# A change to a kernel

A Trainium2 kernel in raw Bass. Each change is traced through the code before it is run; then its result is given, and at the end why.

## The inputs

From the reference program:

~~~python
kernel_name = 'mk_adaln_d2_jaxref_r8_31ac50'
~~~

The reference program's inputs, by name, type and shape:

~~~text
L0_attn_q: float32 [8, 256, 128]
L0_attn_W_query: float32 [16, 128, 8]
L0_attn_W_key: float32 [16, 128, 8]
L0_attn_W_val: float32 [16, 128, 8]
L0_attn_W_out: float32 [16, 8, 128]
L0_ffn_gate_w: float32 [32, 128]
L0_ffn_expert_gate: float32 [32, 64, 128]
L0_ffn_expert_up: float32 [32, 64, 128]
L0_ffn_expert_down: float32 [32, 128, 64]
L0_ffn_shared_gate_w: float32 [64, 128]
L0_ffn_shared_up_w: float32 [64, 128]
L0_ffn_shared_down_w: float32 [128, 64]
L0_c: float32 [8, 128]
L0_wmod: float32 [128, 768]
L1_attn_Wqkv: float32 [128, 384]
L1_attn_bqkv: float32 [384]
L1_attn_Wln: float32 [128, 128]
L1_attn_bln: float32 [128]
L1_ffn_gamma_x: float32 [128]
L1_ffn_gamma_slot: float32 [128]
L1_ffn_slot_embeds: float32 [8, 64, 128]
L1_ffn_w1: float32 [128, 512]
L1_ffn_w2: float32 [512, 128]
L1_c: float32 [8, 128]
L1_wmod: float32 [128, 768]
~~~

## The kernel

This version passes the check below. Parts that the changes do not touch are left out, as marked.

~~~python
# ... lines 1 to 3 stand in the diff
from concourse import mybir
F32 = mybir.dt.float32
F32R = mybir.dt.float32r
ALU = mybir.AluOpType
ACT = mybir.ActivationFunctionType
AX = mybir.AxisListType
P = 128
B, S, D = 8, 256, 128
TB = S // P
TILES = B * TB
# ... lines 14 to 21 stand in the diff
TOPK, GROUPS, TOPG = 8, 8, 4
EPG = E // GROUPS
# ... lines 24 to 28 left out
HC = HID // P
LN_EPS = 1e-5
# ... lines 31 to 37 stand in the diff
    nc.vector.drain()
    for t in range(len(x_tiles)):
        nc.vector.bn_aggr(N["mv"][:, t, :], N["stats"][:, t, :]).then_inc(s[name + "_mv"], 1)
# ... lines 41 to 51 left out
def network(nc, A, out):
    with ExitStack() as ctx:
        def sb(name, shape, dt=F32):
            return ctx.enter_context(nc.sbuf_tensor(name, shape, dt))
        def sems(prefix, names, own=ctx):
# ... lines 57 to 60 left out
        T = {}
        T["x"] = sb("x", [P, TILES, D])
        T["ident"] = sb("ident", [P, P])
        T["ones"] = sb("ones", [P, P])
        T["ones_r"] = sb("ones_r", [P, P], F32R)
        T["mod"] = sb("mod", [P, 4, 3, B])
# ... lines 67 to 73 stand in the diff
        T["wv"] = sb("wv", [P, H, DK])
        T["raw"] = sb("raw", [P, B, P])
        T["wo_b"] = sb("wo_b", [P, B, D])
        T["wqk_hi"] = sb("wqk_hi", [P, 2, P], F32R)
        T["wqk_lo"] = sb("wqk_lo", [P, 2, P], F32R)
# ... lines 79 to 84 left out
        T["wqkv"] = sb("wqkv", [P, 3 * D])
# ... lines 86 to 94 left out
        T["se_hi"] = sb("se_hi", [P, SLOTS], F32R)
        T["se_lo"] = sb("se_lo", [P, SLOTS], F32R)
# ... lines 97 to 107 stand in the diff
        slots(nc, T, out, sems)
def raw_weights(T, last=None):
    return [T["wln_b"][:, :, :], T["raw"][:, :, :], T["gb"][:, :, :], last]
def prepare(nc, T, A, loads, sems):
    with ExitStack() as own:
        def tmp(name, shape, dt=F32):
            return own.enter_context(nc.sbuf_tensor("p_" + name, shape, dt))
        c = tmp("c", [B, 2, P])
        cs = tmp("cs", [B, 2, P])
        ct = tmp("ct", [P, 2, B])
# ... lines 118 to 123 stand in the diff
        mag = tmp("mag", [P, 4, B])
# ... lines 125 to 131 stand in the diff
            def _(sp):
                sp.dma_start(c[:, 0, :], A["L0_c"]).then_inc(s["small"], 16)
# ... lines 134 to 145 left out
            def _(pool):
# ... lines 147 to 154 left out
                for w in (T["gu_hi"], T["gu_lo"]):
# ... lines 156 to 183 stand in the diff
                mod_ps = ps[1][:, 0:12 * B].rearrange("p (a k b) -> p a k b", a=4, k=3)
                nc.vector.tensor_copy(raw[:, :, :], mod_ps[:, :, 2, :]).then_inc(s["raw"], 1)
# ... lines 186 to 196 left out
                nc.vector.tensor_copy(T["g_rows"][:, :], ps[2][0:4 * B, 0:D]).then_inc(s["g_rows"], 1)
# ... lines 198 to 203 left out
                    last = nc.tensor.transpose(ps[0][:, l * B:(l + 1) * B], cs[:, l, :], T["ident"][0:B, 0:B])
# ... lines 205 to 212 left out
                nc.tensor.transpose(ps[2][0:4 * B, 0:D], gates[:, :, :].rearrange("p a b -> p (a b)"), T["ident"][:, :]).then_inc(s["g_ps"], 1)
def need(eng, sem, n):
    if not isinstance(n, int) or n > 0:
        eng.wait_ge(sem, n)
def at(i, n=1):
    return slice(i, i + n) if isinstance(i, int) else bass.ds(i, n)
def attention(nc, T, A, loads, gate_rows, stacks, sems):
    with ExitStack() as own:
        def tmp(name, shape, dt=F32):
            return own.enter_context(nc.sbuf_tensor("a_" + name, shape, dt))
        N, h0 = T["norm"], T["norm"]["h0"]
        ht = tmp("ht", [P, 2, S])
        ht_hi = tmp("ht_hi", [P, S], F32R)
# ... lines 226 to 239 stand in the diff
        shg = tmp("shg", [I, D])
# ... lines 241 to 244 left out
        wmean = tmp("wmean", [P, 2, 2])
# ... lines 246 to 252 stand in the diff
        sn = tmp("sn", [P, SC])
        snm = tmp("snm", [P, SC])
        sr = tmp("sr", [P, SC])
        ring = [own.enter_context(nc.psum_tensor(f"a_ring{i}", [P, 2, S], F32)) for i in range(2)]
        st = [own.enter_context(nc.psum_tensor(f"a_st{i}", [P, 2, S], F32)) for i in range(2)]
        u = own.enter_context(nc.psum_tensor("a_u", [P, 2, S], F32))
        qk = own.enter_context(nc.psum_tensor("a_qk", [P, 2, S], F32))
# ... lines 260 to 278 stand in the diff
            return [(w[:, k, 4 * r:4 * r + 4, :] if k < 2 else w[:, 4 * r:4 * r + 4, :]).rearrange("p a b -> p (a b)") for w in both]
# ... lines 280 to 291 left out
        with nc.Block() as block:
            @block.gpsimd
            def _(pool):
                def low(b, par):
                    pool.wait_ge(s["ht_hi"], b + 1)
# ... lines 297 to 308 stand in the diff
                                        ALU.mult).then_inc(later["wo_b"], 1)
# ... lines 310 to 315 left out
                nc.gpsimd.tensor_tensor(sn[:, :], ss[:, :], T["half"][:, 0:SC], ALU.pow).then_inc(later["sn"], 1)
                norm_pool_rstd(nc, pool, s, "f", TB * SB, T, N, 1)
# ... lines 318 to 353 stand in the diff
                                     ).then_inc(loads["up1"], 16)
# ... lines 355 to 357 left out
                        sp.dma_start(T["raw"][:, :, :].rearrange("d p (e i) -> d (p e) i", e=2),
# ... lines 359 to 381 stand in the diff
                sp.dma_start(T["wln"][:, :], A["L1_attn_Wln"]).then_inc(loads["rows"], 16)
                sp.dma_start(T["bln"][:, :], A["L1_attn_bln"].rearrange("(a n) -> a n", a=1)).then_inc(loads["rows"], 16)
# ... lines 384 to 392 left out
            def _(dve):
                def tiles(b):
                    return [T["x"][:, at(TB * b + t), :].rearrange("p a d -> p (a d)") for t in range(TB)]
                def low(b):
                    dve.wait_ge(s["qk_hi"], b + 1)
                    need(dve, s["stack_out"], STACK_OUT * b)
# ... lines 399 to 422 stand in the diff
                def residual(b):
                    dve.wait_ge(s["xo"], b + 1)
                    xb = T["x"][:, at(TB * b, TB), :].rearrange("p a d -> p (a d)")
                    nc.vector.tensor_tensor(xb, xb, mb[:, 0:S], ALU.add).then_inc(s["x1"], 1)
                def late(n):
                    if 1 <= n <= 12:
                        hi, lo = weight_rows(n - 1)
# ... lines 430 to 475 left out
                def window(b, par, inner=False):
# ... lines 477 to 479 left out
                    for k, (g, qt, ip) in enumerate(STEPS):
                        if isinstance(b, int) and b == B and k in (3, 6):
                            first = [T["x"][:, t, :] for t in range(TB * SB)]
                            if k == 3:
                                dve.wait_ge(s["x1"], SB)
                                norm_vector_stats(nc, dve, s, "f", first, N, 1)
# ... lines 486 to 523 stand in the diff
                def modulated(b, par):
                    act.wait_ge(s["ht_ps"], b + 1)
                    need(act, s["v_ps"], b - 1)
                    need(act, s["qk_ps"], b)
                    nc.scalar.activation(ht[:, par, :], ma[:, 0:S], ACT.Identity, scale=T["mod"][:, L0A, 1, at(b)],
                                         bias=T["mod"][:, L0A, 0, at(b)]).then_inc(s["ht"], 1)
                    act.wait_ge(s["ht"], b + 1)
                    nc.scalar.activation(ht_hi[:, :], ht[:, par, :], ACT.Copy).then_inc(s["ht_hi"], 1)
                def high(b):
# ... lines 533 to 542 stand in the diff
                    if k % HB == 0:
                        need(act, s["pv"], HG * b + g - 1)
                    nc.scalar.activation(pt[:, g % 2, nt, 2 * ip:2 * ip + 2, :], st[k % 2][:, :, :], ACT.Exp,
                                         scale=ATTN_SCALE).then_inc(s["pt"], 1)
                def products(b, half):
# ... lines 548 to 554 stand in the diff
                        nc.scalar.activation(weight_rows(n - 1)[0], ring[(n - 1) % 2][:, :, :].rearrange("p a n -> p (a n)"),
                                             ACT.Copy).then_inc(later["hi"], 1)
                    if n == 13:
                        src = ring[0][:, :, :].rearrange("p a n -> p (a n)")
# ... lines 559 to 562 left out
                        nc.scalar.activation(T["gate_t"][:, :], src[:, 2 * I + P:2 * I + P + E], ACT.Copy).then_inc(later["sh"], 1)
# ... lines 564 to 588 stand in the diff
                high(0)
# ... lines 590 to 597 left out
            def _(pe):
# ... lines 599 to 604 left out
                        last = nc.tensor.transpose(ma[:, t * P:(t + 1) * P], h0[:, t, :], T["ident"][:, :])
                    last.then_inc(s["ht_ps"], 1)
                def values(b, par):
                    need(pe, s["mt"], 2 * b)
                    if isinstance(b, int) and b == 0:
                        pe.wait_ge(s["ht"], 2)
                    for t in range(TB):
                        last = nc.tensor.matmul(ma[:, S + t * P:S + (t + 1) * P], ht[:, par, t * P:(t + 1) * P],
                                                T["wv"][:, :, :].rearrange("p h k -> p (h k)"), start=True, stop=True)
                    last.then_inc(s["v_ps"], 1)
                def project(b):
                    pe.wait_ge(s["ht_lo"], b + 1)
                    need(pe, s["qk_lo"], b)
                    for kind in range(2):
                        dst = qk[:, kind, :]
                        nc.tensor.matmul(dst, T["wqk_hi"][:, kind, :], ht_hi[:, :], start=True, stop=False)
                        nc.tensor.matmul(dst, T["wqk_hi"][:, kind, :], ht_lo[:, :], start=False, stop=False)
                        last = nc.tensor.matmul(dst, T["wqk_lo"][:, kind, :], ht_hi[:, :], start=False, stop=True)
# ... lines 623 to 636 stand in the diff
                        pe.wait_ge(s["v"], b + 1)
                    elif nxt2:
# ... lines 639 to 666 stand in the diff
                        pe.wait_ge(s["us"], 2 * (b + 1))
# ... lines 668 to 675 stand in the diff
                    for t in range(TB):
                        last = nc.tensor.transpose(mb[:, t * P:(t + 1) * P], o[:, t, :, :].rearrange("p h k -> p (h k)"), T["ident"][:, :])
                    last.then_inc(s["ot_ps"], 1)
                def project_out(b):
                    pe.wait_ge(s["ots"], b + 1)
                    w = T["wo_b"][:, at(b), :].rearrange("p a e -> p (a e)")
                    for t in range(TB):
                        last = nc.tensor.matmul(mb[:, t * P:(t + 1) * P], ots[:, t * P:(t + 1) * P], w, start=True, stop=True)
                    last.then_inc(s["xo"], 1)
# ... lines 685 to 698 left out
                            last = nc.tensor.transpose(bank(n % 2)[:, q * P:(q + 1) * P], src, T["ident"][:, :])
# ... lines 700 to 702 left out
                        nc.tensor.transpose(bank(0)[:, 0:I], shg[:, :], T["ident"][0:I, 0:I])
                        nc.tensor.transpose(bank(0)[:, I:2 * I], shu[:, :], T["ident"][0:I, 0:I])
                        nc.tensor.transpose(bank(0)[0:I, 2 * I:2 * I + P], shd[:, :], T["ident"][:, :])
                        nc.tensor.transpose(bank(0)[:, 2 * I + P:2 * I + P + E], gw[:, :], T["ident"][0:E, 0:E]).then_inc(later["sh_ps"], 1)
# ... lines 707 to 710 left out
                            last = nc.tensor.transpose(bank(1)[:, k * P:(k + 1) * P], slot[:, k, :], T["ident"][:, :])
                        last.then_inc(later["slot_ps"], 1)
                def window(b, par, inner=False):
                    front, back, tail, nxt, nxt2 = parts(b, inner)
# ... lines 715 to 747 stand in the diff
                project(0)
                transposed(1)
                windows(pe, window)
def experts(nc, T, A, loads, sems):
    with ExitStack() as own:
        def tmp(name, shape, dt=F32):
            return own.enter_context(nc.sbuf_tensor("e_" + name, shape, dt))
# ... lines 755 to 758 left out
        SU, AW, HL = AHEAD + 1, 3, 4
        N, h0 = T["norm"], T["norm"]["h0"]
        h2_hi = tmp("h2_hi", [P, 2, N2], F32R)
        h2_lo = tmp("h2_lo", [P, 2, N2], F32R)
        ht = tmp("ht", [P, N2])
# ... lines 764 to 786 left out
        g_ps = [own.enter_context(nc.psum_tensor(f"e_g{i}", [P, N2], F32)) for i in range(2)]
        u_ps = [own.enter_context(nc.psum_tensor(f"e_u{i}", [P, N2], F32)) for i in range(2)]
        w_ps = [own.enter_context(nc.psum_tensor(f"e_w{i}", [P, N2], F32)) for i in range(2)]
        y_ps = own.enter_context(nc.psum_tensor("e_y", [P, N2], F32))
# ... lines 791 to 813 left out
                def low(n):
                    pool.wait_ge(s["aw_hi"], n + 1)
                    need(pool, s["down"], n - HL + 1)
                    nc.gpsimd.tensor_tensor(aw_lo[:, n % HL, :], aw[:, n % AW, :], aw_hi[:, n % HL, :].bitcast(F32),
                                            ALU.subtract).then_inc(s["aw_lo"], 1)
# ... lines 819 to 983 left out
                            last = nc.tensor.transpose(o_ps[:, t * P:(t + 1) * P], h0[:, t, :], T["ident"][:, :])
# ... lines 985 to 1025 left out
                def output(q):
                    pe.wait_ge(s["yts"], SB * (q + 1))
                    need(pe, s["ct"], min(q + 2, STEPS))
                    for t in range(NT):
                        last = nc.tensor.transpose(o_ps[:, t * P:(t + 1) * P], yts[:, t * P:(t + 1) * P], T["ident"][:, :])
                    last.then_inc(s["o"], 1)
# ... lines 1032 to 1049 left out
def linear_attention(nc, T, gate_rows, sems):
    with ExitStack() as own:
        def tmp(name, shape, dt=F32):
            return own.enter_context(nc.sbuf_tensor("l_" + name, shape, dt))
# ... lines 1054 to 1056 left out
        N, h0 = T["norm"], T["norm"]["h0"]
# ... lines 1058 to 1067 left out
        ht = tmp("ht", [P, N2])
# ... lines 1069 to 1091 left out
        ht_ps = own.enter_context(nc.psum_tensor("l_ht_ps", [P, N2], F32))
# ... lines 1093 to 1115 left out
                        nc.gpsimd.tensor_tensor(knr[:, :], kn[:, :], T["half"][:, 0:SB], ALU.pow).then_inc(s["knr"], 1)
# ... lines 1117 to 1120 left out
                        nc.gpsimd.tensor_tensor(nq[:, :], n2[:, :], T["half"][:, 0:NT], ALU.pow).then_inc(s["nq"], 1)
# ... lines 1122 to 1163 left out
                def shifted(q):
                    dve.wait_ge(s["bln"], q + 1)
                    xq = T["x"][:, NT * q:NT * (q + 1), :]
                    nc.vector.tensor_tensor(xq, xq, ka_ps[:, :, D:2 * D], ALU.add).then_inc(s["xa"], 1)
# ... lines 1168 to 1263 left out
                        last = nc.tensor.transpose(ht_ps[:, t * P:(t + 1) * P], h0[:, t, :], T["ident"][:, :])
# ... lines 1265 to 1268 left out
                    nc.tensor.matmul(q_ps[:, :], T["wqkv"][:, 0:D], ht[:, :], start=True, stop=True).then_inc(s["q_ps"], 1)
# ... lines 1270 to 1317 left out
                nc.tensor.transpose(m_ps[:, 0:D], T["wqkv"][:, 2 * D:3 * D], T["ident"][:, :])
# ... lines 1319 to 1334 left out
def slots(nc, T, out, sems):
    with ExitStack() as own:
        def tmp(name, shape, dt=F32):
            return own.enter_context(nc.sbuf_tensor("s_" + name, shape, dt))
        N, h0 = T["norm"], T["norm"]["h0"]
        ht = tmp("ht", [P, S])
# ... lines 1341 to 1365 left out
        ma = own.enter_context(nc.psum_tensor("s_ma", [P, 512], F32))
        pc = own.enter_context(nc.psum_tensor("s_c", [P, 2, 512], F32))
        mb = own.enter_context(nc.psum_tensor("s_mb", [P, 512], F32))
# ... lines 1369 to 1391 left out
                    nc.gpsimd.tensor_tensor(norm[:, :], ssum[:, :], T["half"][:, 0:TB], ALU.pow).then_inc(s["norm"], 1)
# ... lines 1393 to 1406 left out
                def tiles(b):
                    if isinstance(b, int):
                        return [T["x"][:, TB * b + t, :] for t in range(TB)]
                    return [T["x"][:, bass.ds(TB * b + t, 1), :].rearrange("p a d -> p (a d)") for t in range(TB)]
# ... lines 1411 to 1417 left out
                        nc.vector.tensor_scalar(norm_m[:, :], norm[:, :], 1e-12, None, ALU.max).then_inc(s["nm"], 1)
# ... lines 1419 to 1464 left out
                            nc.vector.tensor_scalar(d_tok[:, t, :], T["ident"][:, :], m_tok[:, t:t + 1], -1.0,
                                                    ALU.mult, ALU.mult).then_inc(s["d"], 1)
                        dve.wait_ge(s["m_slot"], b + 1)
                        for k in range(SC):
                            nc.vector.tensor_scalar(d_slot[:, k, :], T["ident"][:, :], m_slot[:, k:k + 1], -1.0,
                                                    ALU.mult, ALU.mult).then_inc(s["d"], 1)
                    if nxt:
                        norm_vector_apply(nc, dve, s, "n", tiles(b + 1), N, b + 1)
                nc.vector.tensor_scalar(gdiag[:, :], T["ident"][:, :], T["gx"][:, 0:1], float(D) ** 0.5,
                                        ALU.mult, ALU.mult).then_inc(s["gdiag"], 1)
# ... lines 1475 to 1514 left out
                            last = nc.tensor.transpose(ma[:, t * P:(t + 1) * P], h0[:, t, :], T["ident"][:, :])
# ... lines 1516 to 1546 left out
                            last = nc.tensor.transpose(ma[:, S + t * P:S + (t + 1) * P], xns[par][:, t, 0:D], T["ident"][:, :])
# ... lines 1548 to 1565 left out
                            last = nc.tensor.transpose(mb[:, k * P:(k + 1) * P], sl[:, k, :], T["ident"][:, :])
# ... lines 1567 to 1612 left out
    rows = row_constants()
    arrays["rows_dram"] = rows
    aps["rows"] = nc.dram_tensor("rows_dram", rows.shape, _mybir.dt.from_np(rows.dtype), kind="ExternalInput").ap()
# ... lines 1616 to 1619 left out
~~~

## The check

Each version is built for the chip and then run in the instruction-level simulator with its race detector on. The run must end, and the outputs must be finite and agree with the reference within bounds. A version can fail by a data race, a semaphore race, a deadlock, NaN or inf, wrong values, a read of memory that it has not written, or a refusal by the build. The simulator fills memory that was never written with NaN and refuses most reads of bytes that still belong to an earlier tile.

## Change 1, to the kernel above

~~~diff
--- before.py
+++ after.py
@@ -1,3 +1,4 @@
+import itertools
 from contextlib import ExitStack
 import numpy as np
 import concourse.bass as bass
@@ -14,8 +15,10 @@
 H, DK = 16, 8
 HB = 4
 HG = H // HB
-STACK = P // HB
-M_ROW = 3 * DK
+STACK = 3 * DK
+M_ROW = HB * STACK
+MAXES = 2 * 2 * HB
+QUAD = P // HB
 E, I = 32, 64
 EP = E // 2
 NP = EP + 1
@@ -31,7 +34,11 @@
 ATTN_SCALE = float(1.0 / np.sqrt(DK))
 L0A, L0F, L1A, L1F = range(4)
 def row_constants():
-    return np.ascontiguousarray((np.arange(P) % DK < 2).astype(np.float32)[:, None])
+    rows = np.zeros((P, HG, HB), np.float32)
+    for g, i in itertools.product(range(HG), range(HB)):
+        r = M_ROW + (g % 2) * 2 * HB + 2 * i
+        rows[r:r + 2, g, i] = 1.0
+    return np.ascontiguousarray(rows)
 def norm_vector_stats(nc, dve, s, name, x_tiles, N, n):
     for t, x in enumerate(x_tiles):
         nc.vector.bn_stats(N["stats"][:, t, :], x).then_inc(s[name + "_stats"], 1)
@@ -67,7 +74,7 @@
         T["neg_half"] = sb("neg_half", [P, 8])
         T["half"] = sb("half", [P, 8])
         T["eps"] = sb("eps", [P, 8])
-        T["rows"] = sb("rows", [P, 1])
+        T["rows"] = sb("rows", [P, HG, HB])
         T["wo"] = sb("wo", [P, D])
         T["gates"] = sb("gates", [P, 4, B])
         T["g_rows"] = sb("g_rows", [4 * B, D])
@@ -97,11 +104,18 @@
         T["gb"] = sb("gb", [P, B, D])
         loads = sems("load", ["w2", "gate", "up0", "up1", "down", "down1", "wo", "weights", "rows", "gates0", "gates1", "gates2"])
         gate_rows = nc.dram_tensor("gate_rows", (4 * B, D), F32, kind="Internal").ap()
-        stacks = nc.dram_tensor("stacks", (2, H, STACK, S), F32, kind="Internal").ap()
+        stacks = nc.dram_tensor("stacks", (2 * H * 3, DK, S), F32, kind="Internal").ap()
         T["norm"] = {"stats": sb("stats", [P, TB * SB, 6]), "mv": sb("mv", [P, TB * SB, 2]), "veps": sb("veps", [P, 8]),
                      "rstd": sb("rstd", [P, 8]), "h0": sb("h0", [P, TB * SB, D])}
-        prepare(nc, T, A, loads, sems)
-        attention(nc, T, A, loads, gate_rows, stacks, sems)
+        with ExitStack() as held:
+            def hold(name, shape, dt=F32):
+                return held.enter_context(nc.sbuf_tensor("a_" + name, shape, dt))
+            T["qs"] = [hold(f"qs{i}", [P, HG, S], F32R) for i in range(2)]
+            T["kblk"] = [hold(f"kblk{i}", [P, HG, HB, S], F32R) for i in range(2)]
+            T["vaug"] = [hold(f"vaug{i}", [P, TB * H * QUAD + QUAD // 2]) for i in range(2)]
+            T["nm"] = hold("nm", [P, TB, P])
+            prepare(nc, T, A, loads, sems)
+            attention(nc, T, A, loads, gate_rows, stacks, sems)
         T["w2"] = sb("w2", [P, HC, D])
         experts(nc, T, A, loads, sems)
         linear_attention(nc, T, gate_rows, sems)
@@ -118,6 +132,11 @@
         wmod = tmp("wmod", [P, 2, 6 * D])
         wq = tmp("wq", [P, H, DK])
         wk = tmp("wk", [P, H, DK])
+        wv = tmp("wv", [P, H, DK])
+        def by_group(w, a):
+            return w.rearrange("p (f a i) k -> a p f i k", f=2, a=2)[a]
+        def by_row(w, a):
+            return w.rearrange("p (f i a) k -> a p f i k", i=HB, a=2)[a]
         sgn = tmp("sgn", [P, 4, B])
         raw = tmp("raw", [P, 4, B])
         size = tmp("size", [P, 4, B])
@@ -125,7 +144,7 @@
         gates = T["gates"]
         ps = [own.enter_context(nc.psum_tensor(f"p_ps{i}", [P, 512], F32)) for i in range(3)]
         s = sems("p", ["x", "small", "wqkv", "const", "id0", "cs", "ct_ps", "ct", "mod_ps", "mod", "sgn", "raw", "size", "mag", "gates",
-                       "whi", "wlo", "g_ps", "g_rows", "pad"] +
+                       "whi", "wlo", "vinit", "zero", "blocks", "g_ps", "g_rows", "pad"] +
                  ["f_" + n for n in NORM_SEMS], own)
         with nc.Block() as block:
             @block.sync
@@ -156,28 +175,46 @@
                     nc.gpsimd.memset(w[:, :, EP, :].bitcast(F32), 0.0).then_inc(s["pad"], 1)
                 for w in (T["down_hi"], T["down_lo"]):
                     nc.gpsimd.memset(w[:, EP, :].bitcast(F32), 0.0).then_inc(s["pad"], 1)
+                nc.gpsimd.memset(T["nm"][:, :, :], 0.0).then_inc(s["zero"], 1)
+                for i in range(2):
+                    nc.gpsimd.memset(T["vaug"][i][:, :], 0.0).then_inc(s["vinit"], 1)
+                nc.gpsimd.memset(T["kblk"][0][0:M_ROW, :, :, :].bitcast(F32), 0.0).then_inc(s["zero"], 1)
+                pool.wait_ge(s["vinit"], 2)
+                for i in range(2):
+                    nc.gpsimd.memset(T["vaug"][i][:, 0:TB * H * QUAD].rearrange("p (n k) -> p n k", k=QUAD)
+                                     [:, :, QUAD // 2 + DK:QUAD // 2 + DK + 1], 1.0).then_inc(s["zero"], 1)
                 norm_pool_rstd(nc, pool, s, "f", TB, T, T["norm"], 1)
+                nc.gpsimd.memset(T["kblk"][1][0:M_ROW, :, :, :].bitcast(F32), 0.0).then_inc(s["zero"], 1)
             @block.scalar
             def _(act):
                 act.dma_start(wq[:, :, :], A["L0_attn_W_query"].rearrange("h d k -> d h k")).then_inc(s["wqkv"], 16)
                 act.dma_start(wk[:, :, :], A["L0_attn_W_key"].rearrange("h d k -> d h k")).then_inc(s["wqkv"], 16)
-                act.dma_start(T["wv"][:, :, :], A["L0_attn_W_val"].rearrange("h d k -> d h k")).then_inc(s["wqkv"], 16)
-                act.dma_start(T["rows"][:, :], A["rows"]).then_inc(s["wqkv"], 16)
+                act.dma_start(wv[:, :, :], A["L0_attn_W_val"].rearrange("h d k -> d h k")).then_inc(s["wqkv"], 16)
+                act.dma_start(T["rows"][:, :, :], A["rows"]).then_inc(s["wqkv"], 16)
                 act.wait_ge(s["small"], 64)
                 nc.scalar.activation(cs[:, :, :], c[:, :, :], ACT.Silu).then_inc(s["cs"], 1)
                 act.wait_ge(s["wqkv"], 4 * 16)
-                for j, w in enumerate((wq, wk)):
-                    nc.scalar.activation(T["wqk_hi"][:, j, :], w[:, :, :].rearrange("p h k -> p (h k)"), ACT.Copy).then_inc(s["whi"], 1)
+                for a in range(2):
+                    for j, w in enumerate((wq, wk)):
+                        nc.scalar.activation(by_group(T["wqk_hi"][:, j, :].rearrange("p (h k) -> p h k", k=DK), a), by_row(w[:, :, :], a),
+                                             ACT.Copy).then_inc(s["whi"], 1)
+                for a in range(2):
+                    nc.scalar.activation(by_group(T["wv"][:, :, :], a), by_row(wv[:, :, :], a), ACT.Copy).then_inc(s["whi"], 1)
             @block.vector
             def _(dve):
                 dve.wait_ge(s["const"], 5)
                 nc.vector.tensor_copy(T["ones_r"][:, :], T["ones"][:, :]).then_inc(s["const"], 1)
                 dve.wait_ge(s["ct_ps"], 1)
                 nc.vector.tensor_copy(ct[:, :, :], ps[0][:, 0:2 * B]).then_inc(s["ct"], 1)
-                dve.wait_ge(s["whi"], 2)
-                for j, w in enumerate((wq, wk)):
-                    nc.vector.tensor_tensor(T["wqk_lo"][:, j, :], w[:, :, :].rearrange("p h k -> p (h k)"),
-                                            T["wqk_hi"][:, j, :].bitcast(F32), ALU.subtract).then_inc(s["wlo"], 1)
+                dve.wait_ge(s["whi"], 4)
+                for a in range(2):
+                    for j, w in enumerate((wq, wk)):
+                        hi, lo = (by_group(T[name][:, j, :].rearrange("p (h k) -> p h k", k=DK), a) for name in ("wqk_hi", "wqk_lo"))
+                        nc.vector.tensor_tensor(lo, by_row(w[:, :, :], a), hi.bitcast(F32), ALU.subtract).then_inc(s["wlo"], 1)
+                for i in range(2):
+                    nc.vector.memset(T["qs"][i][M_ROW:P, :, :].bitcast(F32), 0.0).then_inc(s["blocks"], 1)
+                nc.vector.tensor_copy(T["kblk"][0][M_ROW:P, :, :, :], T["rows"][M_ROW:P, :, :].unsqueeze(3).to_broadcast([P - M_ROW, HG, HB, S])
+                                      ).then_inc(s["blocks"], 1)
                 dve.wait_ge(s["x"], 16)
                 norm_vector_stats(nc, dve, s, "f", [T["x"][:, t, :] for t in range(TB)], T["norm"], 1)
                 dve.wait_ge(s["mod_ps"], 1)
@@ -226,14 +263,10 @@
         ht_lo = tmp("ht_lo", [P, S], F32R)
         qk_hi = tmp("qk_hi", [P, 2, S], F32R)
         qk_lo = tmp("qk_lo", [P, 2, S], F32R)
-        ks = [tmp(f"ks{i}", [P, HG, S], F32R) for i in range(2)]
-        qblk = [tmp(f"qblk{i}", [P, HG, HB, S], F32R) for i in range(2)]
-        vaug = [tmp(f"vaug{i}", [P, TB, H, STACK]) for i in range(2)]
+        qs, kblk, vaug, nm = T["qs"], T["kblk"], T["vaug"], T["nm"]
         mx = tmp("mx", [P, TB, HG, HB])
-        nm = tmp("nm", [P, TB, HG, HB, 2])
-        mt = [tmp(f"mt{i}", [2 * HB, 2, S]) for i in range(2)]
         pt = tmp("pt", [P, 2, TB, HB, S])
-        us = tmp("us", [P, HG, S])
+        us = tmp("us", [P, 2, S])
         rec = tmp("rec", [P, TB, H])
         o = tmp("o", [P, TB, H, DK])
         ots = tmp("ots", [P, S])
@@ -246,7 +279,6 @@
         bmean = tmp("bmean", [1, 2, 2])
         slot = tmp("slot", [P, SC, D])
         w1 = tmp("w1", [P, HID])
-        rows = [pt[:, 0, 0, k, :] for k in range(2)]
         slot_sq = tmp("slot_sq", [P, SC, D])
         se_t = slot_sq[:, :, :].rearrange("p c d -> p (c d)")
         ss = tmp("ss", [P, SC])
@@ -260,19 +292,22 @@
         ma = own.enter_context(nc.psum_tensor("a_ma", [P, 512], F32))
         mb = own.enter_context(nc.psum_tensor("a_mb", [P, 512], F32))
         s = sems("a", [c + "_" + n for c in "nf" for n in NORM_SEMS] +
-                 ["ht_ps", "ht", "ht_hi", "ht_lo", "v_ps", "v", "qk_ps", "qk_hi", "qk_lo", "row_q", "row_k", "row_out", "stack_out", "stack0", "stack1", "max",
-                  "s_ps", "nm_hi", "nm", "mt_ps", "mt", "mblk0", "mblk1", "st_ps", "pt", "pv", "us", "ut_ps", "rec", "o",
-                  "ot_ps", "ots", "xo", "x1", "zero0", "zero1", "vinit", "vone"], own)
+                 ["ht_ps", "ht", "ht_hi", "ht_lo", "v_ps", "v", "qk_ps", "qk_hi", "qk_lo", "stack_out", "stack", "max",
+                  "s_ps", "nm_hi", "nm", "mt_ps", "mt", "st_ps", "pt", "pv", "us", "ut_ps", "rec", "o",
+                  "ot_ps", "ots", "xo", "x1", "blocks"], own)
         later = sems("w", ["tr", "hi", "lo", "sh_ps", "sh", "sh_lo", "sq", "ss", "sn", "snm", "sr", "slot_n", "slot_ps", "se_t",
                            "split", "mean0", "mean", "centred", "wo_b"], own)
         ROUNDS = [(k, r) for k in range(3) for r in range(EP // 4)]
-        raw = raw_weights(T, vaug[(B - 2) % 2][:, :, :, :].rearrange("p t h k -> p (t h k)").rearrange("p (a d) -> p a d", d=D))
+        raw = raw_weights(T, vaug[(B - 2) % 2][:, 0:B * D].rearrange("p (a d) -> p a d", d=D))
         RAW = [(gw, "L0_ffn_gate_w"), (shg, "L0_ffn_shared_gate_w"), (shu, "L0_ffn_shared_up_w"), (shd, "L0_ffn_shared_down_w"),
                  (T["wqkv"], "L1_attn_Wqkv"), (w1, "L1_ffn_w1")]
         STEPS = [(g, t, ip) for g in range(HG) for t in range(TB) for ip in range(2)]
         HALF = len(STEPS) // 2
         STACK_OUT, STACK_IN = 6 * 16, (HB + 1) * 16
-        SHIFTS = [[], [0, 1], [], [2, 3]] + [[k] for k in range(4, 8)] + [[], [8, 9]] + [[k] for k in range(10, 16)]
+        LAG = HALF + 3
+        def value_weights(b, g, nt, i):
+            start = (nt * H + HB * g + i) * QUAD + (0 if g % 2 else QUAD // 2)
+            return vaug[b][:, start:start + QUAD]
         def weight_rows(n):
             k, r = ROUNDS[n]
             both = [(T["gu_hi"], T["gu_lo"]), (T["down_hi"], T["down_lo"])][k // 2]
@@ -297,12 +332,7 @@
                     nc.gpsimd.tensor_tensor(ht_lo[:, :], ht[:, par, :], ht_hi[:, :].bitcast(F32), ALU.subtract).then_inc(s["ht_lo"], 1)
                 low(0, 0)
                 norm_pool_rstd(nc, pool, s, "n", TB, T, N, 1)
-                nc.gpsimd.memset(qblk[1][:, :, :, :].bitcast(F32), 0.0).then_inc(s["zero1"], 1)
                 low(1, 1)
-                for i in range(2):
-                    nc.gpsimd.memset(vaug[i][:, :, :, :], 0.0).then_inc(s["vinit"], 1)
-                    pool.wait_ge(s["vinit"], i + 1)
-                    nc.gpsimd.memset(vaug[i][:, :, :, DK:DK + 1], 1.0).then_inc(s["vone"], 1)
                 pool.wait_ge(loads["wo"], 16)
                 pool.wait_ge(loads["gates0"], 16)
                 nc.gpsimd.tensor_tensor(T["wo_b"][:, :, :], T["wo_b"][:, :, :], T["wo"][:, :].unsqueeze(1).to_broadcast([P, B, D]),
@@ -318,36 +348,25 @@
             @block.sync
             def _(sp):
                 def write_stacks(b):
-                    need(sp, s["stack1"], STACK_IN * b)
-                    sp.wait_ge(s["qk_hi"], b + 1)
-                    for kind, c in ((0, 0), (1, 0), (0, 2), (1, 1)):
-                        sp.dma_start(stacks[kind, :, c * DK:(c + 1) * DK, :], qk_hi[:, kind, :].bitcast(F32)).then_inc(s["stack_out"], 16)
-                    sp.wait_ge(s["qk_lo"], b + 1)
-                    for kind, c in ((0, 1), (1, 2)):
-                        sp.dma_start(stacks[kind, :, c * DK:(c + 1) * DK, :], qk_lo[:, kind, :].bitcast(F32)).then_inc(s["stack_out"], 16)
-                def read_stacks(b, half, par):
-                    if half == 0:
-                        sp.wait_ge(s["stack_out"], STACK_OUT * (b + 1))
-                    need(sp, s["st_ps"], 16 * (b - 2) + HALF * (half + 1))
-                    g = slice(2 * half, 2 * half + 2)
+                    need(sp, s["stack"], STACK_IN * b)
+                    rows = stacks[:, :, :].rearrange("(k h c) d s -> k c h d s", k=2, c=3)
+                    for kind, c, name in ((0, 0, "qk_hi"), (1, 0, "qk_hi"), (0, 2, "qk_hi"), (1, 1, "qk_hi"), (0, 1, "qk_lo"), (1, 2, "qk_lo")):
+                        src = qk_lo if name == "qk_lo" else qk_hi
+                        sp.wait_ge(s[name], b + 1)
+                        sp.dma_start(rows[kind, c], src[:, kind, :].bitcast(F32)).then_inc(s["stack_out"], 16)
+                def read_stacks(b, par):
+                    sp.wait_ge(s["stack_out"], STACK_OUT * (b + 1))
+                    need(sp, s["st_ps"], 16 * (b - 1))
+                    rows = stacks[:, :, :].rearrange("(k g i c) d s -> k i (c d) g s", k=2, g=HG, i=HB)
                     for i in range(HB):
-                        sp.dma_start(qblk[par][i * STACK:(i + 1) * STACK, g, i, :].bitcast(F32),
-                                     stacks[0].rearrange("(g i) r s -> i r g s", i=HB)[i, :, g, :]).then_inc(s[f"stack{half}"], 16)
-                    sp.dma_start(ks[par][:, g, :].bitcast(F32),
-                                 stacks[1].rearrange("(g i) r s -> i r g s", i=HB)[:, :, g, :]).then_inc(s[f"stack{half}"], 16)
-                def maxima(b, half, par):
-                    sp.wait_ge(s["mt"], 2 * b + half + 1)
-                    for i in range(HB):
-                        r = i * STACK + M_ROW
-                        sp.dma_start(qblk[par][r:r + 2, 2 * half:2 * half + 2, i, :].bitcast(F32),
-                                     mt[half][2 * i:2 * i + 2, :, :]).then_inc(s[f"mblk{half}"], 16)
+                        sp.dma_start(kblk[par][i * STACK:(i + 1) * STACK, :, i, :].bitcast(F32), rows[1, i]).then_inc(s["stack"], 16)
+                    sp.dma_start(qs[par][0:M_ROW, :, :].bitcast(F32),
+                                 stacks[0:3 * H, :, :].rearrange("(g n) d s -> (n d) g s", g=HG)).then_inc(s["stack"], 16)
                 def gates_onto(i, site, dst):
                     rows = gate_rows[B * site:B * (site + 1), :].rearrange("(a b) d -> a b d", a=1)
                     sp.dma_start(dst[:, :, :], rows.to_broadcast([P, B, D])).then_inc(loads[f"gates{i}"], 16)
                 def window(b, par, inner=False):
                     front, back, tail, nxt, nxt2 = parts(b, inner)
-                    if back:
-                        maxima(b - 1, 1, 1 - par)
                     if isinstance(b, int) and b == B:
                         sp.wait_ge(s["pv"], HG * (B - 1))
                         sp.dma_start(raw[3], A["L0_ffn_expert_up"].rearrange("(p e) i d -> (e i) p d", e=2)[:, EP // 2:EP, :]
@@ -359,23 +378,11 @@
                                      A["L0_ffn_expert_down"][E // 2:E].rearrange("e d i -> d e i")).then_inc(loads["down1"], 16)
                         sp.wait_ge(later["tr"], 6)
                         gates_onto(2, L1F, T["gb"])
-                    if isinstance(b, int) and b == 0:
-                        sp.wait_ge(s["zero1"], 1)
                     if nxt:
                         write_stacks(b + 1)
-                        read_stacks(b + 1, 0, 1 - par)
-                    if front:
-                        maxima(b, 0, par)
-                    if nxt:
-                        read_stacks(b + 1, 1, 1 - par)
-                for k, name in enumerate(("row_q", "row_k")):
-                    sp.wait_ge(s[name], 1)
-                    sp.dma_start(stacks[k, :, M_ROW:STACK, :], rows[k]).then_inc(s["row_out"], 16)
+                        read_stacks(b + 1, 1 - par)
                 write_stacks(0)
-                sp.wait_ge(s["row_out"], 2 * 16)
-                sp.wait_ge(s["zero0"], 1)
-                for half in range(2):
-                    read_stacks(0, half, 0)
+                read_stacks(0, 0)
                 sp.dma_start(gate_rows, T["g_rows"][:, :]).then_inc(loads["rows"], 16)
                 for dst, name in RAW:
                     sp.dma_start(dst[:, :], A[name]).then_inc(loads["weights"], 16)
@@ -399,24 +406,22 @@
                     nc.vector.tensor_tensor(qk_lo[:, :, :], qk[:, :, :], qk_hi[:, :, :].bitcast(F32), ALU.subtract).then_inc(s["qk_lo"], 1)
                 def values(b, par):
                     dve.wait_ge(s["v_ps"], b + 1)
-                    if isinstance(b, int) and b < 2:
-                        dve.wait_ge(s["vone"], b + 1)
                     need(dve, s["pv"], HG * (b - 1))
-                    nc.vector.tensor_copy(vaug[par][:, :, :, 0:DK].rearrange("p t h k -> p (t h) k"),
+                    nc.vector.tensor_copy(vaug[par][:, 0:TB * H * QUAD].rearrange("p (n k) -> p n k", k=QUAD)[:, :, QUAD // 2:QUAD // 2 + DK],
                                           ma[:, S:2 * S].rearrange("p (t k) -> p t k", k=DK)).then_inc(s["v"], 1)
                 def output(b, t):
                     dve.wait_ge(s["ut_ps"], TB * b + t + 1)
-                    ut = mb[:, :].rearrange("p (h k) -> p h k", k=STACK)
+                    ut = mb[:, 0:S].rearrange("p (h k) -> p h k", k=QUAD // 2)
                     nc.vector.reciprocal(rec[:, t, :], ut[:, :, DK]).then_inc(s["rec"], 1)
                     dve.wait_ge(s["rec"], TB * b + t + 1)
                     nc.vector.tensor_tensor(o[:, t, :, :], ut[:, :, 0:DK], rec[:, t, :].unsqueeze(2).to_broadcast([P, H, DK]),
                                             ALU.mult).then_inc(s["o"], 1)
                 def negate(b, half):
                     dve.wait_ge(s["max"], 16 * b + HALF * (half + 1))
-                    need(dve, s["mt_ps"], 2 * b + half - 1)
+                    need(dve, s["mt_ps"], 2 * b + half)
                     g = slice(2 * half, 2 * half + 2)
-                    m, hi, lo = (a.rearrange("p t g i -> p t (g i)") for a in
-                                 (mx[:, :, g, :], nm[:, :, g, :, 0], nm[:, :, g, :, 1]))
+                    m = mx[:, :, g, :].rearrange("p t g i -> p t (g i)")
+                    hi, lo = (nm[:, :, M_ROW + l:M_ROW + MAXES:2] for l in range(2))
                     nc.vector.tensor_scalar(hi.bitcast(F32R), m, -1.0, None, ALU.mult).then_inc(s["nm_hi"], 1)
                     dve.wait_ge(s["nm_hi"], 2 * b + half + 1)
                     nc.vector.scalar_tensor_tensor(lo.bitcast(F32R), m, -1.0, hi, ALU.mult, ALU.subtract).then_inc(s["nm"], 1)
@@ -486,38 +491,34 @@
                             else:
                                 dve.wait_ge(s["ht_ps"], B)
                                 norm_vector_apply(nc, dve, s, "f", first, N, 1)
-                        if tail and k == 7:
-                            output(b - 2, 0)
                         if front:
                             dve.wait_ge(s["s_ps"], 16 * b + k + 1)
                             nc.vector.tensor_reduce(mx[:, qt, g, 2 * ip:2 * ip + 2], ring[k % 2][:, :, :], AX.X, ALU.max).then_inc(s["max"], 1)
-                            if nxt2 and k == 1:
-                                norm_vector_stats(nc, dve, s, "n", tiles(b + 2), N, b + 2)
-                            if k == 3:
-                                values(b, par)
-                            if nxt and k == 6:
-                                low(b + 1)
-                            if k == 9:
-                                negate(b, 0)
-                            if k == 15:
-                                negate(b, 1)
-                        if nxt2 and k == 5:
+                        if front and k in (7, 15):
+                            negate(b, k // HALF)
+                        if tail and k == 0:
+                            output(b - 2, 0)
+                        if tail and k == 3:
+                            output(b - 2, 1)
+                        if nxt and k == 5:
+                            low(b + 1)
+                        if front and k == 6:
+                            values(b, par)
+                        if nxt2 and k == 8:
+                            norm_vector_stats(nc, dve, s, "n", tiles(b + 2), N, b + 2)
+                        if nxt2 and k == 11:
                             dve.wait_ge(s["ht_ps"], b + 2)
                             norm_vector_apply(nc, dve, s, "n", tiles(b + 2), N, b + 2)
-                        if tail and k == 9:
-                            output(b - 2, 1)
-                        if tail and k == 15:
+                        if tail and k == 12:
                             residual(b - 2)
                         if isinstance(b, int) and b >= B:
                             late(16 * (b - B) + k)
                 norm_vector_stats(nc, dve, s, "n", tiles(1), N, 1)
-                nc.vector.memset(rows[0], 0.0).then_inc(s["row_q"], 1)
-                dve.wait_ge(s["row_q"], 1)
-                nc.vector.tensor_scalar(rows[1], rows[0], T["rows"][:, 0:1], None, ALU.add).then_inc(s["row_k"], 1)
                 low(0)
                 dve.wait_ge(s["ht_ps"], 1)
                 norm_vector_apply(nc, dve, s, "n", tiles(1), N, 1)
-                nc.vector.memset(qblk[0][:, :, :, :].bitcast(F32), 0.0).then_inc(s["zero0"], 1)
+                nc.vector.tensor_copy(kblk[1][M_ROW:P, :, :, :], T["rows"][M_ROW:P, :, :].unsqueeze(3).to_broadcast([P - M_ROW, HG, HB, S])
+                                      ).then_inc(s["blocks"], 1)
                 windows(dve, window)
             @block.scalar
             def _(act):
@@ -533,10 +534,10 @@
                     act.wait_ge(s["qk_ps"], b + 1)
                     need(act, s["stack_out"], STACK_OUT * b)
                     nc.scalar.activation(qk_hi[:, :, :], qk[:, :, :], ACT.Copy).then_inc(s["qk_hi"], 1)
-                def maxima(b, half):
+                def maxima(b, half, par):
                     act.wait_ge(s["mt_ps"], 2 * b + half + 1)
-                    need(act, s[f"mblk{half}"], 16 * HB * b)
-                    nc.scalar.activation(mt[half][:, :, :].bitcast(F32R), ma[0:2 * HB, :].rearrange("p (g n) -> p g n", g=2), ACT.Copy).then_inc(s["mt"], 1)
+                    nc.scalar.activation(qs[par][M_ROW:M_ROW + MAXES, 2 * half:2 * half + 2, :],
+                                         ma[M_ROW:M_ROW + MAXES, 0:S].unsqueeze(1).to_broadcast([MAXES, 2, S]), ACT.Copy).then_inc(s["mt"], 1)
                 def exponentials(b, k):
                     g, nt, ip = STEPS[k]
                     act.wait_ge(s["st_ps"], 16 * b + k + 1)
@@ -548,7 +549,7 @@
                     act.wait_ge(s["pv"], HG * b + HG // 2 * (half + 1))
                     if half == 0:
                         need(act, s["ut_ps"], TB * b)
-                    nc.scalar.activation(us[:, 2 * half:2 * half + 2, :], u[:, :, :], ACT.Copy).then_inc(s["us"], 1)
+                    nc.scalar.activation(us[:, half, :], u[:, half, :], ACT.Copy).then_inc(s["us"], 1)
                 def late(n):
                     if 1 <= n <= 12:
                         act.wait_ge(later["tr"], n)
@@ -564,25 +565,26 @@
                 def window(b, par, inner=False):
                     front, back, tail, nxt, nxt2 = parts(b, inner)
                     for k in range(16):
-                        if nxt and k == 5:
+                        if back and k == 2:
+                            maxima(b - 1, 1, 1 - par)
+                        if nxt and k == 4:
                             high(b + 1)
-                        if back and k == 1:
-                            maxima(b - 1, 1)
-                        if tail and k == 3:
-                            products(b - 2, 1)
-                        if nxt2 and k == 13:
-                            modulated(b + 2, par)
-                        if tail and k == 12:
+                        if back and k == 5:
+                            products(b - 1, 0)
+                        if tail and k == 7:
                             act.wait_ge(s["ot_ps"], b - 1)
                             need(act, s["xo"], b - 2)
                             nc.scalar.activation(ots[:, :], mb[:, 0:S], ACT.Copy).then_inc(s["ots"], 1)
-                        if front and k == 11:
-                            maxima(b, 0)
-                        if back and k == 10:
-                            products(b - 1, 0)
-                        for n in SHIFTS[k]:
-                            if back:
-                                exponentials(b - 1, n)
+                        if front and k == 10:
+                            maxima(b, 0, par)
+                        if back and k == 13:
+                            products(b - 1, 1)
+                        if nxt2 and k == 14:
+                            modulated(b + 2, par)
+                        if back and k < LAG:
+                            exponentials(b - 1, k + 16 - LAG)
+                        if front and k >= LAG:
+                            exponentials(b, k - LAG)
                         if isinstance(b, int) and b >= B:
                             late(16 * (b - B) + k)
                 modulated(0, 0)
@@ -623,14 +625,15 @@
                     last.then_inc(s["qk_ps"], 1)
                 def scores(b, k, par):
                     g, qt, ip = STEPS[k]
-                    if k % HALF == 0:
-                        pe.wait_ge(s[f"stack{k // HALF}"], STACK_IN * (b + 1))
+                    if k == 0:
+                        pe.wait_ge(s["stack"], STACK_IN * (b + 1))
+                        if isinstance(b, int) and b == 1:
+                            pe.wait_ge(s["blocks"], 1)
                     if k > 1 or not isinstance(b, int) or b > 0:
                         pe.wait_ge(s["max"], 16 * b + k - 1)
-                    for a in range(2):
-                        last = nc.tensor.matmul(ring[k % 2][:, a, :], qblk[par][:, g, 2 * ip + a, qt * P:(qt + 1) * P],
-                                                ks[par][:, g, :], start=True, stop=True)
-                    last.then_inc(s["s_ps"], 1)
+                    nc.tensor.matmul(ring[k % 2][:, :, :].rearrange("p a n -> p (a n)"), qs[par][0:M_ROW, g, qt * P:(qt + 1) * P],
+                                     kblk[par][0:M_ROW, g, 2 * ip:2 * ip + 2, :].rearrange("p a n -> p (a n)"),
+                                     start=True, stop=True).then_inc(s["s_ps"], 1)
                 def maxima(b, half, nxt2):
                     pe.wait_ge(s["nm"], 2 * b + half + 1)
                     if half == 0:
@@ -639,28 +642,28 @@
                         pe.wait_ge(s["ht"], b + 3)
                     else:
                         pe.wait_ge(s["mt"], 2 * b + 1)
-                    for g in range(2):
-                        for t in range(TB):
-                            last = nc.tensor.transpose(ma[0:2 * HB, g * S + t * P:g * S + (t + 1) * P],
-                                                       nm[:, t, 2 * half + g, :, :].rearrange("p i l -> p (i l)"), T["ident"][:, :])
+                    for t in range(TB):
+                        last = nc.tensor.transpose(ma[:, t * P:(t + 1) * P], nm[:, t, :], T["ident"][:, :])
                     last.then_inc(s["mt_ps"], 1)
                 def shifted(b, k, par):
                     g, nt, ip = STEPS[k]
                     if k % HALF == 0:
-                        pe.wait_ge(s[f"mblk{k // HALF}"], 16 * HB * (b + 1))
+                        pe.wait_ge(s["mt"], 2 * b + k // HALF + 1)
                     need(pe, s["pt"], 16 * b + k - 1)
-                    nc.tensor.matmul(st[k % 2][:, :, :].rearrange("p a n -> p (a n)"), ks[par][:, g, nt * P:(nt + 1) * P],
-                                     qblk[par][:, g, 2 * ip:2 * ip + 2, :].rearrange("p a n -> p (a n)"),
-                                     start=True, stop=True).then_inc(s["st_ps"], 1)
+                    for a in range(2):
+                        last = nc.tensor.matmul(st[k % 2][:, a, :], kblk[par][:, g, 2 * ip + a, nt * P:(nt + 1) * P], qs[par][:, g, :],
+                                                start=True, stop=True)
+                    last.then_inc(s["st_ps"], 1)
                 def products(b, g, par):
                     pe.wait_ge(s["pt"], 16 * b + HB * (g + 1))
-                    if g in (0, HG // 2):
-                        need(pe, s["us"], 2 * b + g // 2)
+                    half = g // 2
+                    if g % 2 == 0:
+                        need(pe, s["us"], 2 * b + half)
                     for nt in range(TB):
                         for i in range(HB):
-                            last = nc.tensor.matmul(u[i * STACK:(i + 1) * STACK, g % 2, :], vaug[par][:, nt, HB * g + i, :],
-                                                    pt[:, g % 2, nt, i, :], start=(nt == 0), stop=(nt == TB - 1),
-                                                    skip_group_check=True)
+                            last = nc.tensor.matmul(u[i * QUAD:(i + 1) * QUAD, half, :], value_weights(par, g, nt, i),
+                                                    pt[:, g % 2, nt, i, :], start=(g % 2 == 0 and nt == 0),
+                                                    stop=(g % 2 == 1 and nt == TB - 1), skip_group_check=True)
                     last.then_inc(s["pv"], 1)
                 def heads(b, t):
                     if t == 0:
@@ -668,8 +671,8 @@
                         need(pe, s["x1"], b)
                     else:
                         pe.wait_ge(s["o"], TB * b + t)
-                    for g in range(HG):
-                        last = nc.tensor.transpose(mb[:, g * P:(g + 1) * P], us[:, g, t * P:(t + 1) * P], T["ident"][:, :])
+                    for half in range(2):
+                        last = nc.tensor.transpose(mb[:, half * P:(half + 1) * P], us[:, half, t * P:(t + 1) * P], T["ident"][:, :])
                     last.then_inc(s["ut_ps"], 1)
                 def outputs_transposed(b):
                     pe.wait_ge(s["o"], TB * (b + 1))
@@ -715,33 +718,32 @@
                     for k in range(16):
                         if front:
                             scores(b, k, par)
-                        for n in SHIFTS[k]:
-                            if back:
-                                shifted(b - 1, n, 1 - par)
+                        if back and k < LAG:
+                            shifted(b - 1, k + 16 - LAG, 1 - par)
+                        if front and k >= LAG:
+                            shifted(b, k - LAG, par)
+                        if back and k % 4 == 0:
+                            products(b - 1, k // 4, 1 - par)
+                        if back and k == 1:
+                            maxima(b - 1, 1, nxt)
+                        if tail and k == 2:
+                            heads(b - 2, 1)
                         if nxt and k == 3:
                             project(b + 1)
-                        if tail and k == 1:
-                            products(b - 2, HG - 1, par)
-                        if back and k == 0:
-                            maxima(b - 1, 1, nxt)
-                        if front and k == 2:
+                        if front and k == 5:
                             values(b, par)
-                        if back and k in (5, 9, 13):
-                            products(b - 1, k // 4 - 1, 1 - par)
                         if tail and k == 6:
-                            heads(b - 2, 0)
-                        if nxt2 and k == 12:
+                            outputs_transposed(b - 2)
+                        if front and k == 9:
+                            maxima(b, 0, nxt2)
+                        if isinstance(b, int) and b == 2 and k == 10:
+                            pe.wait_ge(later["wo_b"], 1)
+                        if tail and k == 10:
+                            project_out(b - 2)
+                        if nxt2 and k == 13:
                             transposed(b + 2)
-                        if tail and k == 8:
-                            heads(b - 2, 1)
-                        if tail and k == 11:
-                            outputs_transposed(b - 2)
-                        if front and k == 10:
-                            maxima(b, 0, nxt2)
-                        if isinstance(b, int) and b == 1 and k == 15:
-                            pe.wait_ge(later["wo_b"], 1)
-                        if tail and k == 13:
-                            project_out(b - 2)
+                        if back and k == 15:
+                            heads(b - 1, 0)
                         if isinstance(b, int) and b >= B:
                             late(16 * (b - B) + k)
                 transposed(0)
~~~

### Trace

1. Hunks in order.
 - Constants: `STACK` 32→24, `M_ROW` 24→96, `MAXES`=16, `QUAD`=32; `rows` becomes [128,4,4].
 - DRAM `stacks` becomes (96,8,256). `qs`, `kblk`, `vaug`, `nm` move to `held`, opened around `prepare` and `attention`.
 - `prepare`: local `wv`, permuted copies of wq/wk/wv, memsets, `kblk[0]` constant rows.
 - `attention`: `us` halves, `mt` and the old tiles go, semaphores are renamed, `LAG`=11 replaces `SHIFTS`.
 - Pool and SP: vaug setup and maxima DMAs removed; one `stack` semaphore.
 - DVE, ACT and PE: new `negate`, `maxima`, `scores`, `shifted`, `products`, `heads` and window positions; the `wo_b` wait moves.

2. Space. Held: qs 8192 + kblk 32768 + vaug 8320 + nm 1024 = 50304 B, plus us 2048 = 52352 B. The old tiles came to 8192+32768+8192+256+4096+4096 = 57600 B, so attention shrinks. Prepare gains the held 50304 B, but its large visible temporary is `wmod`, 6144 B, against attention's 16384 B `pt` and more. No growth of the peak is visible.

3. Head permutation. `by_group` puts original head (f,i,a) into slot (f,a,i), for wq, wk and wv alike. Both sides have shape [p,2,4,8], and merged they need at most three free dims. `whi` reaches 4 after the q/k copies, matching `wait_ge(s["whi"], 4)`. The rearrangement puts `a` before `p` and indexes it away, leaving p in dim 0, as the operand rule in the Trainium skill's "SBUF — State Buffer" asks. Whether the builder's AP takes that form is not printed.

4. Does the output undo the permutation? `value_weights` starts at n*32+16 for even g: values land at local rows 0..7, the one at 8, zeros after, since the next slot's first 16 columns are zero. Odd g starts at n*32: values at 16..23, one at 24. So u row = 32i+16(g%2)+d. After `heads`, column = 128·half+32i+16(g%2)+d, and `k=QUAD // 2` gives index (f,i,a), the original head. `ut[:, :, DK]` is the ones column. Values agree.

5. u accumulation. u is 2×256 fp32, one bank. g=0,nt=0 starts; g=0,nt=1 and g=1 add; g=2 starts half 1. That start clears bits for the whole bank in each quadrant, but "PSUM — Partial Sum Buffer" in the Trainium skill says bits, not data, and half 0 is finished by then. Can ACT read half 0 while PE writes half 1? `need(pe, s["us"], 2 * b + half)` at g=2 needs 2b+1, the half 0 copy. At g=0 it needs 2b, the previous batch's half 1 copy. No collision.

6. DRAM stacks. Writes go to index (k h c); reads use `k i (c d) g s`, with c stride 2048 and d stride 256, which merge to 24 rows. `rows[1, i]` is [24,4,256], like its destination. qs takes `(n d)`, n=12, giving 96 rows in the same i,c,d order. Q holds hi,lo,hi and K holds hi,hi,lo. Counts: 5 reads×16=80=`STACK_IN`, 6 writes×16=96=`STACK_OUT`. Overwriting stacks waits for `stack` 80b; reading waits for `stack_out` 96(b+1).

7. Tile reuse. `read_stacks(b)` waits for st_ps 16(b-1), which is all of batches 0..b-2. The same-parity tile belongs to b-2, so it is free. For b+1=3 in window 2, 32 arrives at PE k=10 of window 2. SP blocks nobody in that window, and scores(3,0) waits in window 3.

8. Maxima. `nm` columns 96..111 hold 96+8(g%2)+2i+l. The row constant has ones at exactly these rows for (g,i). ACT copies ma[96:112,0:256] into both groups of the half; for each head the unselected fourteen rows meet zeros in kblk. Rows 112..127 of qs are memset and those of kblk come from zero constants. Starts at partition 96 with 16 or 32 rows fit one quadrant. Both halves share nm columns now, and `need(dve, s["mt_ps"], 2 * b + half)` covers every earlier transpose.

9. Is anything read unwritten? nm is zeroed whole in prepare, and so are kblk rows 0..95. vaug is zeroed, then `wait_ge(s["vinit"], 2)` precedes the ones. kblk[1] rows 96..127 are written by DVE before its windows; `shifted(1, ..)` is the first to read them, behind the `blocks` wait at scores(1,0). Each later use is covered by that one write.

10. ma bank. Before maxima(b,0), PE waits for v b+1, so DVE's read is over. Before values(b) it waits for mt 2b, so ACT's maxima read is over. maxima(b-1,1) waits for ht b+2, so modulated(b+1) has read. `transposed`'s own waits are left out, but its place between maxima(b,0) and the next maxima(b,1) is unchanged.

11. Deadlock, middle window b. PE k=1 maxima(b-1,1) needs negate at DVE k=15 and modulated at ACT k=14 of window b-1. ACT k=2 copies it; PE k=3 shifted(b-1,8) needs it. PE k=3 project, ACT k=4 high, DVE k=5 low follow. PE k=5 values, DVE k=6 and k=7 negate, PE k=9 maxima, ACT k=10, PE k=11 shifted(b,0). Each waits on an earlier k or, as negate does, on the scores and reduce of its own k.

12. Exponentials. Products(b-1,g) at PE k=0,4,8,12 need indices 3,7,11,15, done at ACT k=14 of the last window, then 2,6,10. Exponentials(b,0) at k=11 need pv 4b-1, given at k=8; exponentials(b,4) at k=15 need 4b, given at k=12. ACT products at k=5 and 13 need PE k=4 and 12.

13. mb chain. heads(b-1,0) at k=15 needs us from ACT k=13 and x1 from DVE k=12. Output 0 at DVE k=0, heads 1 at k=2, output 1 at k=3, transpose k=6, ots k=7, project_out k=10. us half 0 is rewritten at ACT k=5 behind ut_ps 2(b-1), from heads(b-2,1) at k=2. No cycle, and each mb writer waits for its reader.

14. First and last windows. In window 0 no back work exists, and shifted(0,0..4) runs from k=11. Window 8 finishes batch 7 up to heads(7,0) and window 9 its tail. `raw[3]` over vaug[0] waits for pv 28, batch 6, its last reader; 1024 of 1040 columns are used.

15. The `wo_b` wait moves from b==1,k=15 to b==2,k=10 under `isinstance(b, int)`. If window 2 is a register-driven iteration, the wait is never emitted; `windows` is left out. Is project_out(0) then unordered? PE has already passed project(2), waiting for ht_lo 3. Pool's first two lows precede the `wo_b` multiply in printed order, so the third low comes after it unless a left-out line places it earlier. A Pool instruction counts complete only when all eight cores are, and each core goes in order, so ht_lo 3 implies the multiply finished. Ordered with or without the explicit wait, though whether the detector follows this is not printed.

16. Scores and st shapes. Scores use K=96, M=128, N=512, one bank. st takes two N=256 starts into disjoint columns of one bank, neither accumulating. Both are legal.

17. Nothing followed to a failure. The riskiest access is project_out(0) reading `wo_b`, closed by the explicit wait or by `pe.wait_ge(s["ht_lo"], b + 1)`; next is the shared u bank, closed by the `us` wait. Remaining doubt lies in the partition-second rearrange and in the left-out waits. The forecast is a pass.

Verdict before the run: it passes the check (chance of passing: 77 in 100).

### Result

The version was refused by the build.

~~~text
AssertionError: Cannot rearrange SBTensorHandle or PSumTensorHandle across different partitions
  line 117, in network: prepare(nc, T, A, loads, sems)
  line 188, in prepare: @block.scalar
  line 199, in _: nc.scalar.activation(by_group(T["wqk_hi"][:, j, :].rearrange("p (h k) -> p h k", k=DK), a), by_row(w[:, :, :], a),
  line 137, in by_group: return w.rearrange("p (f a i) k -> a p f i k", f=2, a=2)[a]
~~~

## Trying a fix

The message refuses a `rearrange` of an on-chip tensor that moves its partition axis. In `by_group`, the pattern `p (f a i) k -> a p f i k` puts `a` ahead of `p`; the index `[a]` that would bring `p` back to the front is applied only afterwards, so the refusal comes first. The caller named is the first ACT copy into `T["wqk_hi"]`; lines 117, 188, 199 and 137 are line numbers of the build. The change added both helpers, and `by_row` has the same slip in `p (f i a) k -> a p f i k`. Step 3 saw the form and left its acceptance open. A repair can choose parity `a` while `p` stays in dim 0. Splitting in place and indexing the `a` axis does so in the two helpers, for all q, k and v callers at once. The printed `k c h d s` and `k i (c d) g s` patterns act on DRAM.

~~~diff
--- before.py
+++ after.py
@@ -135,7 +135,7 @@
         wv = tmp("wv", [P, H, DK])
         def by_group(w, a):
-            return w.rearrange("p (f a i) k -> a p f i k", f=2, a=2)[a]
+            return w.rearrange("p (f a i) k -> p f a i k", f=2, a=2)[:, :, a, :, :]
         def by_row(w, a):
-            return w.rearrange("p (f i a) k -> a p f i k", i=HB, a=2)[a]
+            return w.rearrange("p (f i a) k -> p f i a k", i=HB, a=2)[:, :, :, a, :]
         sgn = tmp("sgn", [P, 4, B])
         raw = tmp("raw", [P, 4, B])
~~~

Both helpers now keep `p` first and return the same elements in shape [128,2,4,8], so source and destination still match and the permutation is unchanged. No tile, count or wait moves. The views have at most three free dims. The build stopped early in `prepare`, so a second fault in the DRAM patterns, the broadcasts, the space total or the new window order may have been hidden; that is the main risk, and a pass is more likely than not. Chance of passing: 77 in 100.

The patched version passed the check.

The run confirms that both helpers build with `p` kept first and that the patched version passes; it was not run on a chip. The patch cures the fault and gives up nothing of the change: each view names the same elements, and no wait or count moves. The two edits were run together, so the refusal of `by_row` on its own was not shown. No printed place outside the two helpers needed mending.

## Why change 1 failed

The deciding rule comes from the message: a rearrange of an `SBTensorHandle` or `PSumTensorHandle` may not move another axis ahead of the partitions, even in an intermediate view. Before the change these weights were viewed on chip as `"p h k -> p (h k)"`, and the head order was left alone, so the partition axis stayed first throughout.

On a chip. The build refuses this version, so no program exists and nothing reaches a chip.

The trace in hindsight. Step 3 left the fault open. It tested only the view left after `[a]`, and set the rest aside with "Whether the builder's AP takes that form is not printed." The dim 0 rule that the step cited is about an instruction's operand, and the final view meets it. The builder refuses the intermediate view before that.

The printed code gave a warning. The neighbouring on-chip views that the change adds keep `p` first, such as `"p (n k) -> p n k"`, and the passing code does so in `"p (a k b) -> p a k b"`. Patterns that move an inner axis to the front stand on DRAM tensors, such as `"h d k -> d h k"` on `A["L0_attn_W_query"]`. In the printed code only `by_group` and `by_row` do it on SBUF. The last step did list "the partition-second rearrange" as a doubt, yet ranked `wo_b` and the shared `u` bank as riskier.

Step 15 rests on a chain through `ht_lo` whose deciding lines are partly left out, so its order without the explicit wait is likely at best, though step 17 calls it closed. The patched version's pass does not show which of the two waits gave the order.

To carry over. When a change adds a rearranged view of an SBUF or PSUM tensor, check that the partition axis is first in the rearrange's own result, before any index is applied. A form used on DRAM tensors is no evidence that it is accepted on chip.
